# Two-layer decoder: attention, routed experts, ternary projections, hash experts, gated feed-forward

A Trainium2 kernel in raw Bass, and a series of changes to it. Each change is traced through the code, then its result is given.

The kernel takes four sequences of 256 tokens through two attention layers, a mixture of experts after the first, hash-routed experts after the second, and a ternary gated feed-forward. Each engine runs its own instruction list, and counted semaphores are the only order between engines. The vector engine takes norm statistics into `mv`, gpsimd turns them into `rstd`, and a running turn number (`head`, `context`, `router`, `tail`, then 5 * B upward) fixes the count that each side waits for. The tensor engine transposes and multiplies into the eight PSUM banks of `ps`, and the scalar and vector engines copy the results out. In the final feed-forward bank 6 is shared by `rounded_turned` and `down`, while banks 0 to 5 hold gate and up products in rotation.

## The inputs

The reference program's inputs, by name, type and shape:

~~~text
x: float32 [4, 256, 256]
ctx_2048: float32 [4, 256, 256]
itok_BxS_13_99985: int32 [4, 256]
L0_attn_Wqkv: float32 [256, 768]
L0_attn_Wo: float32 [256, 256]
L0_ffn_Wg: float32 [16, 256]
L0_ffn_W1: float32 [16, 176, 256]
L0_ffn_W3: float32 [16, 176, 256]
L0_ffn_W2: float32 [16, 256, 176]
L0_ffn_Ws1: float32 [352, 256]
L0_ffn_Ws3: float32 [352, 256]
L0_ffn_Ws2: float32 [256, 352]
L1_attn_w_qkv: float32 [768, 256]
L1_attn_w_proj: float32 [256, 256]
L1_ffn_w_gate: float32 [1024, 256]
L1_ffn_w_up: float32 [1024, 256]
L1_ffn_w_down: float32 [256, 1024]
L1_ffn_ln_weight: float32 [1024]
~~~

## The kernel

This version passes the check below. Parts that the changes do not touch are left out, as marked.

~~~python
from contextlib import ExitStack
import numpy as np
import concourse.bass as bass
from concourse import mybir
ALU = mybir.AluOpType
ACT = mybir.ActivationFunctionType
AX = mybir.AxisListType
F32 = mybir.dt.float32
F16 = mybir.dt.float16
BF16 = mybir.dt.bfloat16
I32 = mybir.dt.int32
U32 = mybir.dt.uint32
RADD = bass.bass_isa.ReduceOp.add
RMAX = bass.bass_isa.ReduceOp.max
P = 128
B, S, D = 4, 256, 256
T = B * S
KT = D // P
JT = S // P
H, HD = 16, 16
G4 = H // 4
QKV = 3 * D
INTER, E0 = 176, 16
SHARED = 2 * INTER
MOE_ROWS = E0 * INTER + SHARED
MOE_TILES = -(-MOE_ROWS // P)
MOE_PAD = MOE_TILES * P
E1, F1 = 4, 256
HASH_TILES = E1 * F1 // P
VOCAB = 12500
INNER = 1024
LN_EPS, RMS_EPS = 1e-5, 1e-6
ROUND = 12582912.0
# ... lines 34 to 36 left out
MASKED = -1e30
MAX_BANKS = (2, 4, 0)
W_COLS = KT * MOE_PAD
W_SLICE = W_COLS // B
TERN = 2048
C_ID, C_QK, C_KQ, C_COS, C_SIN, C_SELH, C_PAD = 0, P, 2 * P, 3 * P, 3 * P + 32, 3 * P + 64, 3 * P + 80
C_COLS = C_PAD + 12
# ... lines 44 to 70 left out
    def __init__(self, sem, per):
        self.sem, self.per = sem, per
    def at(self, turn, k):
        return turn * self.per + k
def decoder(nc, x, tok, w0, wg, ctxT, w1, w3, w2, tern, lnw, const, ident16, sel0, sel1, out):
    ctx = ExitStack()
    with ctx:
# ... lines 78 to 86 left out
        def sig(name, per=1):
            return Signal(ctx.enter_context(nc.semaphore(name)), per)
# ... lines 89 to 216 left out
        ps = ctx.enter_context(nc.psum_tensor("ps", [P, 8, 512], F32))
        def bank16(n, dt=F16):
            return ps[:, n, :].bitcast(dt)
# ... lines 220 to 314 left out
        xb = xs[:, :, :].rearrange("p (b j) d -> p b j d", b=B)
        def head(it):
            b = it % B
            return (b if b < 2 else 3 * b - 3) if it < B else 3 * B + (2 * b - 1 if b else 0)
        def context(b):
            return 3 * b + 2 if b < B - 1 else 3 * B - 2
        def router(b):
            return 3 * b + 4 if b < B - 2 else 2 * b + B + 1
        def tail(b):
            return 3 * B + (2 * b + 2 if b < B - 1 else 2 * B - 1)
        def q_head(b):
            return B + (2 * b - 1 if b else 0)
# ... lines 327 to 329 left out
        def _(sp):
            sp.dma_start(xb[:, 0:1], x_v[:, 0:1]).then_inc(d_x.sem, 16)
            sp.dma_start(cst[:, :], const).then_inc(d_c.sem, 16)
            sp.dma_start(w0s[:, 0:KT * QKV], w0[:, 0:KT * QKV]).then_inc(d_wqkv.sem, 16)
            sp.dma_start(id16[:, :], ident16).then_inc(d_c.sem, 16)
            sp.dma_start(xb[:, 1:B], x_v[:, 1:B]).then_inc(d_rest.sem, 16)
            sp.dma_start(w0s[:, KT * QKV:2048], w0[:, KT * QKV:2048]).then_inc(d_w0.sem, 16)
            sp.dma_start(w0s[:, 2048:2080], wg).then_inc(d_w0.sem, 16)
            sp.dma_start(cs[:, :, :, :], ctxT).then_inc(d_ctx.sem, 16)
            sp.dma_start(sel1s[:, :], sel1).then_inc(d_sel.sem, 16)
            sp.dma_start(tki[:, :], tok).then_inc(d_sel.sem, 16)
            sp.wait_ge(w0_lo.sem, 2)
            def load_slices(b):
                for n, w in enumerate((w1, w3, w2)):
                    sp.dma_start(stage[:, n, :], w[:, bass.ds(b * W_SLICE, W_SLICE)]).then_inc(d_wst.sem, 16)
            load_slices(0)
            with sp.Fori(1, B) as b:
                sp.wait_ge(wst_lo.sem, b * 3)
                load_slices(b)
            sp.wait_ge(av_ok.sem, av_ok.at(B - 2, 4))
            sp.dma_start(sel0s[:, :], sel0).then_inc(d_sel0.sem, 16)
            sp.wait_ge(wst_lo.sem, 3 * B)
            for n in range(4):
                if n >= 2:
                    sp.wait_ge(abs_ok.sem, n - 1)
                sp.dma_start(tstage[:, n % 2, :], tern[:, n * TERN:(n + 1) * TERN]).then_inc(d_abs[n % 2].sem, 16)
            for n in range(4):
                sp.wait_ge(abs_ok.sem, n + 3 if n < 2 else 4)
                if n >= 2:
                    sp.wait_ge(tern_q.sem, n - 1)
                sp.dma_start(tstage[:, n % 2, :], tern[:, n * TERN:(n + 1) * TERN]).then_inc(d_ts[n % 2].sem, 16)
            sp.wait_ge(x_ok.sem, 2 * B + 2)
            sp.dma_start(lnwb[:, :], lnw[None, :].to_broadcast([P, INNER])).then_inc(d_lnw.sem, 16)
            with sp.Fori(0, B) as b:
                sp.wait_ge(f_add.sem, 2 * b + 2)
                sp.dma_start(out_v[:, bass.ds(b, 1)], xb[:, bass.ds(b, 1)]).then_inc(d_out.sem, 16)
            sp.wait_ge(d_out.sem, 16 * B)
        @block.gpsimd
        def _(g):
            def rsqrt_ln(ln):
                g.wait_ge(veps.sem, ln + 1)
                g.tensor_tensor(rstd[:, :], ve[:, :], half[:, 0:2], ALU.pow).then_inc(rstd_ok.sem, 1)
            def split_lo(b, n):
                g.wait_ge(wst_hi.sem, wst_hi.at(b, n + 1))
                g.tensor_tensor(wl[n][:, bass.ds(b * W_SLICE, W_SLICE)], stage[:, n, :],
                                wh[n][:, bass.ds(b * W_SLICE, W_SLICE)], ALU.subtract).then_inc(wst_lo.sem, 1)
            g.memset(half[:, 0:2], -0.5)
            g.memset(half[:, 2:8], -1.0)
            g.memset(half[:, 10:11], RMS_EPS)
            for vt in vts:
                g.memset(vt[:, :, :, :], 0.0)
            g.memset(qst[:, :, :, 48:64], 0.0)
            g.memset(kst[:, :, :, 48:64], 0.0)
            g.memset(zero16[:, :], 0.0)
            g.memset(mtok[:, :, :, :], 0.0)
            g.memset(ctk[:, :, :], 1.0).then_inc(k_pool.sem, 1)
            g.wait_ge(k_pool.sem, 1)
            for vt in vts:
                g.memset(vt[:, :, :, HD:HD + 1], 1.0).then_inc(k_pool.sem, 1)
            rsqrt_ln(head(0))
            g.wait_ge(c_amax.sem, 1)
            g.partition_all_reduce(cam2[:, :], cam[:, :], P, RMAX).then_inc(c_all.sem, 1)
# ... lines 392 to 394 left out
            g.tensor_tensor(cl[:, :, :, :], cs[:, :, :, :], ch[:, :, :, :], ALU.subtract).then_inc(c_lo.sem, 1)
            rsqrt_ln(head(1))
            for b in range(B):
                if b:
                    rsqrt_ln(router(b - 1))
                split_lo(b, 0)
                split_lo(b, 1)
                rsqrt_ln(context(b))
                if b < B - 2:
                    rsqrt_ln(head(b + 2))
                split_lo(b, 2)
            rsqrt_ln(router(B - 1))
            n = 0
            g.wait_ge(abs_ok.sem, B)
            g.wait_ge(cw_ok.sem, B + 1)
            g.partition_all_reduce(aall[:, :], asum[:, :], P, RADD).then_inc(p_step.sem, 1)
            g.wait_ge(p_step.sem, 1)
            g.tensor_tensor(wsc[:, 2:5], aall[:, 2:8:2], aall[:, 3:8:2], ALU.add).then_inc(p_step.sem, 1)
            g.wait_ge(p_step.sem, 2)
            g.tensor_scalar(wms[:, 2:5], wsc[:, 2:5], 1.0 / (INNER * D), 1e-5, ALU.mult, ALU.max)
            g.tensor_scalar(wms[:, 0:1], aall[:, 0:1], 1.0 / (QKV * D), 1e-5, ALU.mult, ALU.max)
            g.tensor_scalar(wms[:, 1:2], aall[:, 1:2], 1.0 / (D * D), 1e-5, ALU.mult, ALU.max).then_inc(p_step.sem, 1)
            g.wait_ge(p_step.sem, 3)
            g.tensor_tensor(winv[:, :], wms[:, :], half[:, 2:7], ALU.pow).then_inc(p_step.sem, 1)
            g.wait_ge(p_step.sem, 4)
            rsqrt_ln(head(B))
            step = 4
            for n in range(4):
                g.wait_ge(d_ts[n % 2].sem, 16 * (n // 2 + 1))
                parts = [(0, QKV * KT, 0), (QKV * KT, TERN, 1)] if n == 0 else [(0, TERN, n + 1)]
                w = tstage[:, n % 2, :]
                for a, z, k in parts:
                    g.tensor_scalar(w[:, a:z], w[:, a:z], winv[:, k:k + 1], ROUND, ALU.mult, ALU.add).then_inc(p_step.sem, 1)
                step += len(parts)
                g.wait_ge(p_step.sem, step)
                g.tensor_scalar(w, w, ROUND - 1.0, ROUND + 1.0, ALU.max, ALU.min).then_inc(p_step.sem, 1)
                step += 1
                g.wait_ge(p_step.sem, step)
                g.tensor_scalar(wt[:, n, :], w, -ROUND, None, ALU.add).then_inc(tern_q.sem, 1)
            rsqrt_ln(head(B + 1))
            for b in range(B):
                rsqrt_ln(tail(b))
                if b < B - 2:
                    rsqrt_ln(head(B + b + 2))
            rsqrt_ln(5 * B)
            g.wait_ge(d_lnw.sem, 16)
            for t in range(2 * B):
                b, j = divmod(t, 2)
                if j == 0 and b < B - 1:
                    rsqrt_ln(5 * B + b + 1)
                if t >= 2:
                    g.wait_ge(f_q.sem, t - 1)
                for c in range(2):
                    g.wait_ge(f_h.sem, f_h.at(t, c + 1))
                    g.tensor_tensor(fw[:, j, c * 512:(c + 1) * 512], fh[:, j, c * 512:(c + 1) * 512],
                                    lnwb[:, c * 512:(c + 1) * 512], ALU.mult).then_inc(f_w.sem, 1)
                g.wait_ge(f_sq.sem, t + 1)
                g.tensor_tensor(sse[:, j:j + 1], ssq[:, j:j + 1], half[:, 10:11], ALU.add).then_inc(p_step.sem, 1)
                g.wait_ge(p_step.sem, step + t + 1)
                g.tensor_tensor(rms[:, j:j + 1], sse[:, j:j + 1], half[:, 0:1], ALU.pow).then_inc(f_p.sem, 1)
        @block.tensor
        def _(pe):
# ... lines 457 to 480 left out
            def stack(it, u):
                if u == 0:
                    pe.wait_ge(qk_st.sem, qk_st.at(it, 2))
                    pe.wait_ge(v_ok.sem, v_ok.at(it, 2))
                if u == 2:
                    pe.wait_ge(st_a.sem, st_a.at(it, 1))
                if u == 3:
                    pe.wait_ge(st_d.sem, st_d.at(it, 1))
                src = (qst, kst)[u % 2]
                for pair in range(4):
                    for j in range(JT):
                        h = 8 * (u // 2) + 2 * pair
                        mm = pe.transpose(bank16(6 + u % 2)[:, pair * S + j * P:pair * S + (j + 1) * P],
                                          src[:, j, h:h + 2, :].rearrange("p h c -> p (h c)"), id16[:, :])
                mm.then_inc(st_T.sem, 1)
# ... lines 496 to 571 left out
            def first_turn(it):
                if it < B:
                    turn32(y, y_ok.sem, head(it) + 1)
                else:
                    turn16(q_head(it - B))
            def project(it, j):
                if j == 0:
                    pe.wait_ge(f_lo.sem if it < B else q_ev.sem, (head(it) if it < B else q_head(it - B)) + 1)
                else:
                    pe.wait_ge(rope_ok.sem, rope_ok.at(it, 1))
                    pe.wait_ge(v_ok.sem, v_ok.at(it, 1))
                lh = lambda kt: yTh[:, kt, j * P:(j + 1) * P]
                ll = lambda kt: yTl[:, kt, j * P:(j + 1) * P]
                for bank, a, z in ((6, 0, 512), (7, 512, QKV)):
                    if it < B:
                        mm = three(ps[:, bank, 0:z - a], lh, ll, lambda kt: W(w0h, kt, a, z), lambda kt: W(w0l, kt, a, z))
                    else:
                        for kt in range(KT):
                            mm = pe.matmul(ps[:, bank, 0:z - a], lh(kt), wt[:, 0, kt * QKV + a:kt * QKV + z],
                                           start=(kt == 0), stop=(kt == 1))
                mm.then_inc(qkv_ok.sem, 1)
# ... lines 593 to 608 left out
            def phase_a(it, more, router_of=None):
                scores_exp(it, 0)
                if more:
                    if it > B:
                        pe.wait_ge(f_lo.sem, 3 * B + it - B)
                    elif 0 < it < B:
                        pe.wait_ge(x_ok.sem, 2 * it)
                    first_turn(it + 1)
                scores_exp(it, 1)
# ... lines 618 to 654 left out
            def phase_b0(b, more):
# ... lines 656 to 671 left out
                if b == 0:
                    pe.wait_ge(c_done.sem, 1)
                pe.wait_ge(q_ev.sem, b + 1)
                for j in range(JT):
                    for kt in range(KT):
# ... lines 677 to 681 left out
            def phase_b1(b, more):
# ... lines 683 to 685 left out
                next_scores(it, more, (4,))
                pe.wait_ge(q_ev.sem, q_output(b) + 1)
                for j in range(JT):
                    for kt in range(KT):
# ... lines 690 to 695 left out
                turn32(yr, y_ok.sem, tail(b) + 1)
            def experts(half_, tiles, first, gate, up, down, sel, weights, sums_read=None, between=()):
                t0 = half_ * 512
                def inner(p, par, read):
# ... lines 700 to 712 left out
                def spread(p, par):
                    pe.matmul(ps[:, 6 + par, :], sel(p, par), weights[:, t0:t0 + 512],
                              start=True, stop=True).then_inc(e_c.sem, 1)
                def outer(p, par, done, last):
                    pe.wait_ge(e_lo.sem, done)
# ... lines 718 to 732 left out
                if sums_read:
                    pe.wait_ge(x_ok.sem, sums_read)
                for k in range(2):
                    pe.matmul(ps[:, k, :], zero16[:, 0:P], zero16[:, :], start=True, stop=False, skip_group_check=True)
                with pe.Fori(1, tiles // 2) as p:
                    for par in range(2):
                        inner(p, par, 2 * p + (first + par - 1))
                        outer(p - 1, par, 2 * p + (first + par - 1), False)
                last = tiles // 2
                if tiles % 2:
                    inner(last, 0, first + tiles - 2)
                for i in range(2 * last - 2, tiles):
                    outer(i // 2, i % 2, first + i + 1, i == tiles - 1)
            pe.wait_ge(d_c.sem, 32)
            W = lambda t, kt, a, z: t[:, kt * QKV + a:kt * QKV + z]
            WO = lambda t, kt: t[:, 1536 + kt * D:1536 + (kt + 1) * D]
            WG = lambda t, kt: t[:, 2048 + kt * E0:2048 + (kt + 1) * E0]
            first_turn(0)
            pe.wait_ge(w0_lo.sem, 1)
            project(0, 0)
            project(0, 1)
            pe.wait_ge(t_ok.sem, 1)
            for n in range(2 * B):
                mm = pe.transpose(bank16(5)[0:E1, n * P:(n + 1) * P], toh[:, n, :], id16[:, :])
            mm.then_inc(t_T.sem, 1)
            for u in range(4):
                stack(0, u)
            pe.wait_ge(k_dve.sem, 1)
            pe.wait_ge(k_pool.sem, 3)
            pe.wait_ge(cw_ok.sem, 1)
            for n in range(6):
                scores_max(0, n)
            maxima_turned(0)
            for b in range(B):
                phase_a(b, b < B - 1, b - 1 if b else None)
# ... lines 768 to 773 left out
            pe.wait_ge(d_sel0.sem, 16)
            for half_ in range(2):
                experts(half_, MOE_TILES, half_ * MOE_TILES,
                        lambda a, kt, p, par: (wh, wl)[a][0][:, bass.ds(p * 256 + (kt * MOE_PAD + par * P), P)],
                        lambda a, kt, p, par: (wh, wl)[a][1][:, bass.ds(p * 256 + (kt * MOE_PAD + par * P), P)],
                        lambda a, p, par: (wh, wl)[a][2][:, bass.ds(p * 512 + par * D, D)],
                        lambda p, par: sel0s[:, bass.ds(p * 256 + par * P, P)], cT, 2 * B + 1 if half_ else None,
                        () if half_ else (lambda: router_norm_turned(B - 1), last_routed))
            pe.wait_ge(tern_q.sem, 4)
            first_turn(B)
            for j in range(JT):
                project(B, j)
            for u in range(4):
                stack(B, u)
# ... lines 788 to 795 left out
            for half_ in range(2):
                experts(half_, HASH_TILES, 2 * MOE_TILES + half_ * HASH_TILES,
                        lambda a, kt, p, par: cflat[a][:, bass.ds(p * 512 + (kt * D + par * P), P)], None,
                        lambda a, p, par: cflat[a][:, bass.ds(p * 512 + par * D, D)],
                        lambda p, par: sel1s[:, bass.ds(p * 256 + par * P, P)], cT1, 3 * B + 3 if half_ else None)
            def gate_up(t):
                b, j = divmod(t, 2)
                pe.wait_ge(q_ev.sem, 3 * B + b + 1)
                for c in range(2):
                    u = 2 * t + c
                    if u >= 3:
                        pe.wait_ge(f_h.sem, u - 2)
                    for w in range(2):
                        for kt in range(KT):
                            mm = pe.matmul(ps[:, 2 * (u % 3) + w, :], fyT[:, b % 2, kt, j * P:(j + 1) * P],
                                           wt[:, 1 + w, kt * INNER + c * 512:kt * INNER + (c + 1) * 512],
                                           start=(kt == 0), stop=(kt == 1))
                        mm.then_inc(f_gu.sem, 1)
            def rounded_turned(b):
                pe.wait_ge(q_ok.sem, 3 * B + b + 1)
                for kt in range(KT):
                    for j in range(JT):
                        mm = pe.transpose(bank16(6)[:, kt * S + j * P:kt * S + (j + 1) * P],
                                          qq[:, j, kt * P:(kt + 1) * P], id16[:, :])
                mm.then_inc(q_T.sem, 1)
            def down(t):
                b, j = divmod(t, 2)
                pe.wait_ge(f_q.sem, t + 1)
                pe.wait_ge(q_ev.sem, 3 * B + min((t + 1) // 2 + 2, B))
                for c in range(8):
                    mm = pe.transpose(bank16(6)[:, c * P:(c + 1) * P], fq[:, j, c * P:(c + 1) * P], id16[:, :])
                mm.then_inc(f_qT.sem, 1)
                if t:
                    pe.wait_ge(f_add.sem, t)
                pe.wait_ge(f_ev.sem, t + 1)
                for c in range(8):
                    mm = pe.matmul(ps[:, 7, 0:D], fqT[:, j, c, :], wt[:, 3, c * D:(c + 1) * D],
                                   start=(c == 0), stop=(c == 7))
                mm.then_inc(f_dn.sem, 1)
            pe.wait_ge(x_ok.sem, 3 * B + 4)
            rounded_turned(0)
            gate_up(0)
            for t in range(2 * B):
                if t < 2 * B - 1:
                    gate_up(t + 1)
                if t % 2 == 0 and t < 2 * B - 2:
                    rounded_turned(t // 2 + 1)
                if t:
                    down(t - 1)
            down(2 * B - 1)
        @block.scalar
        def _(act):
            first_cols = KT * QKV
            def split_hi(turn, dst, bank=7):
                act.wait_ge(fT.sem, turn + 1)
                act.activation(dst, ps[:, bank, :].rearrange("p (k t) -> p k t", k=KT), ACT.Copy).then_inc(f_hi.sem, 1)
            def quantised(turn):
                act.wait_ge(q_T.sem, turn + 1)
                act.activation(yTh[:, :, :], bank16(7)[:, 0:KT * S].rearrange("p (k t) -> p k t", k=KT),
                               ACT.Copy).then_inc(q_ev.sem, 1)
            def stacks(it, j):
                act.wait_ge(rope_ok.sem, rope_ok.at(it, j + 1))
                q = rr[:, j, 0:D].rearrange("p (h c) -> p h c", h=H)
                k = rr[:, j, D:2 * D].rearrange("p (h c) -> p h c", h=H)
                act.activation(vts[it % 2][:, j, :, 0:HD], ps[:, 7, 0:D].rearrange("p (h c) -> p h c", h=H), ACT.Copy,
                               scale=1.0 if it < B else scal[:, j:j + 1]).then_inc(v_ok.sem, 1)
                for slot in range(2):
                    act.activation(qst[:, j, :, slot * HD:(slot + 1) * HD], q, ACT.Copy)
                    last = act.activation(kst[:, j, :, 2 * slot * HD:(2 * slot + 1) * HD], k, ACT.Copy)
                last.then_inc(qk_hi.sem, 1)
            def turned_queries(it, u):
                act.wait_ge(st_T.sem, st_T.at(it, 2 * u + 1))
                act.activation(qTs[it % 2][:, 4 * u:4 * u + 4, :], bank16(6)[:, :].rearrange("p (a t) -> p a t", a=4),
                               ACT.Copy).then_inc(st_a.sem, 1)
            def maxima_high(it):
                act.wait_ge(mx_ok.sem, mx_ok.at(it, 12))
                for j in range(JT):
                    last = act.activation(mtok[:, j, :, 0:H], nmx[:, j, None, :].to_broadcast([P, 2, H]), ACT.Copy)
                last.then_inc(m_hi.sem, 1)
# ... lines 875 to 885 left out
            def first_turn(it):
                if it < B:
                    split_hi(head(it), yTh[:, :, :])
                else:
                    quantised(q_head(it - B))
# ... lines 891 to 904 left out
            def phase_a(it, more, router_of=None):
# ... lines 906 to 917 left out
                if more:
                    stacks(it + 1, 0)
                exponentials(it, 4)
                if more:
                    stacks(it + 1, 1)
                exponentials(it, 5)
                if it == 0:
# ... lines 925 to 931 left out
            def start(it):
                if it == 0:
                    act.wait_ge(d_wqkv.sem, 16)
                    act.activation(w0h[:, 0:first_cols], w0s[:, 0:first_cols], ACT.Copy).then_inc(w0_hi.sem, 1)
                first_turn(it)
                if it == 0:
                    act.wait_ge(d_w0.sem, 32)
                    act.activation(w0h[:, first_cols:], w0s[:, first_cols:], ACT.Copy).then_inc(w0_hi.sem, 1)
                    act.wait_ge(k_pool.sem, 3)
                stacks(it, 0)
                stacks(it, 1)
                if it == 0:
                    act.wait_ge(t_T.sem, 1)
                    act.activation(cT1[:, :], bank16(5)[0:E1, 0:T], ACT.Copy).then_inc(cw_ok.sem, 1)
                for u in range(2):
                    turned_queries(it, u)
                maxima_high(it)
                maxima_turned(it)
            start(0)
            for b in range(B):
                more = b < B - 1
                phase_a(b, more, b - 1 if b else None)
                split_hi(context(b), yTh[:, :, :])
                if b:
# ... lines 956 to 971 left out
            def tile(n, par, recycled):
# ... lines 973 to 977 left out
                act.activation(hh[:, par, :], hc[:, par, :], ACT.Copy).then_inc(e_hi.sem, 1)
            def experts(tiles, first, parts=()):
                for par in range(2):
                    tile(first + par, par, first > 0)
                    if par < len(parts):
                        magnitudes(parts[par])
                with act.Fori(1, tiles // 2) as p:
                    for par in range(2):
                        tile(2 * p + (first + par), par, True)
                if tiles % 2:
                    tile(first + tiles - 1, 0, True)
                for part in parts[2:]:
                    magnitudes(part)
# ... lines 991 to 993 left out
            for b in range(B):
# ... lines 995 to 1000 left out
                split_hi(3 * B + b, yah[:, :, b * S:(b + 1) * S])
            for half_ in range(2):
                experts(HASH_TILES, 2 * MOE_TILES + half_ * HASH_TILES)
            def rounded_turned(b):
                act.wait_ge(q_T.sem, 3 * B + b + 1)
                act.activation(fyT[:, b % 2, :, :], bank16(6)[:, 0:KT * S].rearrange("p (k t) -> p k t", k=KT),
                               ACT.Copy).then_inc(q_ev.sem, 1)
            def silu(t, c):
                b, j = divmod(t, 2)
                u = 2 * t + c
                act.wait_ge(f_gu.sem, f_gu.at(u, 1))
                act.activation(fs[:, j, c * 512:(c + 1) * 512], ps[:, 2 * (u % 3), :], ACT.Silu,
                               scale=gg[:, b % 2, 0, j:j + 1]).then_inc(f_sil.sem, 1)
            def squares(t):
                j = t % 2
                act.wait_ge(f_h.sem, f_h.at(t, 2))
                act.activation(fsq[:, j, :], fh[:, j, :], ACT.Square, scale=float(INNER) ** -0.5,
                               accum_out=ssq[:, j:j + 1]).then_inc(f_sq.sem, 1)
            def down(t):
                act.wait_ge(f_qT.sem, t + 1)
                act.activation(fqT[:, t % 2, :, :], bank16(6)[:, :].rearrange("p (c t) -> p c t", c=8),
                               ACT.Copy).then_inc(f_ev.sem, 1)
            rounded_turned(0)
            silu(0, 0)
            silu(0, 1)
            for t in range(2 * B):
                more = t < 2 * B - 1
                if more:
                    silu(t + 1, 0)
                squares(t)
                if more:
                    silu(t + 1, 1)
                if t % 2 == 0 and t < 2 * B - 2:
                    rounded_turned(t // 2 + 1)
                if t:
                    down(t - 1)
            down(2 * B - 1)
        @block.vector
        def _(dve):
            start, count = [0], [0]
            sites = [0]
            def alone():
                dve.tensor_copy(idle[:, sites[0]:sites[0] + 1], cst[:, 0:1])
                sites[0] += 1
# ... lines 1045 to 1048 left out
            TT, TS = dve.tensor_tensor, dve.tensor_scalar
# ... lines 1050 to 1053 left out
            def to_e4m3_part(out16, src, e, m, part):
                if part == 0:
                    return TS(e.bitcast(U32), src.bitcast(U32), 0x7F800000, None, ALU.bitwise_and)
                if part == 1:
                    return TS(m, e, FP8_LEAST, FP8_ROUND, ALU.max, ALU.mult)
                if part == 2:
                    return TT(e, src, m, ALU.add)
                return TT(out16, e, m, ALU.subtract)
            def moments_of(ln, b):
                for j in range(JT):
                    last = dve.bn_stats(st[:, j, :], tile_of(b, j))
                last.then_inc(stats.sem, 1)
                dve.wait_ge(stats.sem, ln + 1)
                for j in range(JT):
                    last = dve.bn_aggr(mv[:, j, :], st[:, j, :])
                last.then_inc(moments.sem, 1)
                dve.wait_ge(moments.sem, ln + 1)
                TS(ve[:, :], mv[:, :, 1], LN_EPS, None, ALU.add).then_inc(veps.sem, 1)
            def normalised(ln, b, dst=y):
                dve.wait_ge(rstd_ok.sem, ln + 1)
                for j in range(JT):
                    last = TS(dst[:, j, :], tile_of(b, j), mv[:, j, 0:1], rstd[:, j:j + 1], ALU.subtract, ALU.mult)
                last.then_inc(y_ok.sem, 1)
                dve.wait_ge(y_ok.sem, ln + 1)
            def tile_of(b, j):
                return xs[:, bass.ds(2 * b + j, 1), :].rearrange("p a d -> p (a d)")
            def constants_made():
                dve.wait_ge(d_c.sem, 32)
                dve.tensor_copy(idb[:, :], ident)
                dve.tensor_copy(mask_qk[:, :, :], cst[:, None, C_QK:C_QK + P].to_broadcast([P, 4, P]))
                dve.tensor_copy(mask_kq[:, :, :], cst[:, None, C_KQ:C_KQ + P].to_broadcast([P, 4, P]))
                dve.tensor_copy(gm[:, :, 4:12], cst[:, None, C_PAD:C_PAD + 8].to_broadcast([P, JT, 8]))
                dve.tensor_copy(mk[:, :, 16:20], cst[:, None, C_PAD:C_PAD + 4].to_broadcast([P, JT, 4]))
                dve.tensor_copy(selh[:, :, :], cst[:, C_SELH:C_SELH + H, None].to_broadcast([P, H, P])).then_inc(k_dve.sem, 1)
            def token_experts():
                dve.wait_ge(d_sel.sem, 32)
                dve.memset(tge[:, :, 0:1], 1.0)
                dve.memset(tge[:, :, E1:E1 + 1], 0.0)
                link(dve.tensor_copy(tkf[:, :], tki[:, :]))
                for e in range(1, E1):
                    last = TS(tge[:, :, e], tkf[:, :], float(e * (VOCAB // E1)), None, ALU.is_ge)
                link(last)
                TT(toh[:, :, :], tge[:, :, 0:E1], tge[:, :, 1:E1 + 1], ALU.subtract).then_inc(t_ok.sem, 1)
            def first_weights_low(part):
                a, z = ((0, KT * QKV), (KT * QKV, 2080))[part]
                dve.wait_ge(w0_hi.sem, part + 1)
                TT(w0l[:, a:z], w0s[:, a:z], w0h[:, a:z], ALU.subtract).then_inc(w0_lo.sem, 1)
            flat = lambda t: t[:, :, :, :].rearrange("p e k d -> p (e k d)")
            def context_amax():
                dve.wait_ge(d_ctx.sem, 16)
                dve.tensor_reduce(cam[:, :], blocks(cs), AX.X, ALU.max, apply_absolute_value=True).then_inc(c_amax.sem, 1)
            def context_scaled():
                dve.wait_ge(c_all.sem, 1)
# ... lines 1107 to 1117 left out
            def split_lo(turn, dst, high, bank=7):
                dve.wait_ge(f_hi.sem, turn + 1)
                TT(dst, ps[:, bank, :].rearrange("p (k t) -> p k t", k=KT), high, ALU.subtract).then_inc(f_lo.sem, 1)
            def int8(src, scales):
# ... lines 1122 to 1130 left out
                link(last)
                TS(qq[:, :, :], qf[:, :, :], -ROUND, 127.0, ALU.add, ALU.min).then_inc(q_ok.sem, 1)
            def low_parts(it, j):
                dve.wait_ge(qk_hi.sem, qk_hi.at(it, j + 1))
# ... lines 1135 to 1142 left out
            def maximum(it, n):
# ... lines 1144 to 1146 left out
                for par in range(2):
                    dve.tensor_reduce(nmx[:, int(n % 3 > 0), first + par:first + 2 * heads:2],
                                      ps[:, MAX_BANKS[n % 3] + par, :].rearrange("p (h k) -> p h k", k=width),
                                      AX.X, ALU.max, negate=True).then_inc(mx_ok.sem, 1)
            def maxima_low(it):
                dve.wait_ge(m_hi.sem, m_hi.at(it, 1))
                for j in range(JT):
                    last = TT(mtok[:, j, :, H:2 * H], nmx[:, j, None, :].to_broadcast([P, 2, H]), mtok[:, j, :, 0:H], ALU.subtract)
                last.then_inc(m_lo.sem, 1)
# ... lines 1156 to 1158 left out
            def normal(it, grp):
# ... lines 1160 to 1165 left out
                last.then_inc(o_ok.sem, 1)
            def first_norm(it):
                normalised(head(it), it % B)
                if it >= B:
                    int8(y, [(scal[:, :], 0)])
            def first_low(it):
                if it < B:
                    split_lo(head(it), yTl[:, :, :], yTh[:, :, :])
            def queries_keys(it, j):
                dve.wait_ge(qkv_ok.sem, qkv_ok.at(it, j + 1))
                if it < B:
                    qk = ps[:, 6, :].rearrange("p (h c) -> p h c", c=HD)
                    cosb = cst[:, None, C_COS + HD * j:C_COS + HD * (j + 1)].to_broadcast([P, 2 * H, HD])
                    TT(rA[:, :].rearrange("p (h c) -> p h c", c=HD), qk, cosb, ALU.mult)
                    pairs = lambda t: t.rearrange("p (h c two) -> p h c two", c=HD // 2, two=2)
                    for s_ in range(2):
                        sinb = cst[:, C_SIN + HD * j:C_SIN + HD * (j + 1)].rearrange("p (c two) -> p c two", two=2)[:, None, :, s_]
                        last = TT(pairs(rB[:, :])[:, :, :, s_], pairs(ps[:, 6, :])[:, :, :, 1 - s_],
                                  sinb.to_broadcast([P, 2 * H, HD // 2]), ALU.mult)
                    link(last)
                    TT(rr[:, j, :], rA[:, :], rB[:, :], ALU.add).then_inc(rope_ok.sem, 1)
                else:
                    TS(rr[:, j, :], ps[:, 6, :], scal[:, j:j + 1], None, ALU.mult).then_inc(rope_ok.sem, 1)
                dve.wait_ge(rope_ok.sem, rope_ok.at(it, j + 1))
            def router_low(b):
                split_lo(router(b), yal[:, :, b * S:(b + 1) * S], yah[:, :, b * S:(b + 1) * S], bank=0)
            def router_scores(b):
                dve.wait_ge(lg_ok.sem, b + 1)
                lg = ps[:, 1, 0:2 * E0].rearrange("p (j e) -> p j e", j=JT)
                link(dve.tensor_reduce(lnm[:, :], lg, AX.X, ALU.max, negate=True))
                TT(lgt[:, :, :], lg, lnm[:, :, None].to_broadcast([P, JT, E0]), ALU.add).then_inc(lg_d.sem, 1)
            def router_groups(b):
                dve.wait_ge(lg_ex.sem, b + 1)
# ... lines 1199 to 1230 left out
            def phase_a(it, more, router_of=None):
# ... lines 1232 to 1266 left out
                if more:
                    turned_keys(it + 1, 1)
                if more and it >= B:
                    maximum(it + 1, 0)
                turned(it, 3)
                normal(it, 2)
                if it == 0:
                    context_rounded(3)
                if more and it >= B:
                    maximum(it + 1, 1)
                normal(it, 3)
# ... lines 1278 to 1280 left out
            def next_maxima(it, more, ns):
                for n in ns:
                    if more:
                        maximum(it + 1, n)
            def begin(it):
                if it == 0:
                    dve.wait_ge(d_x.sem, 16)
                    moments_of(0, 0)
                    constants_made()
                    normalised(0, 0)
                    first_weights_low(0)
                first_low(it)
                queries_keys(it, 0)
                if it == 0:
                    token_experts()
                    context_amax()
                queries_keys(it, 1)
                for j in range(JT):
                    low_parts(it, j)
                for u in range(2):
                    turned_keys(it, u)
                maximum(it, 0)
                moments_of(head(it + 1), 1)
                for n in range(1, 6):
                    maximum(it, n)
                maxima_low(it)
                first_norm(it + 1)
            xj = lambda b: xs[:, bass.ds(2 * b, 2), :]
            blocks = lambda t: t[:, :, :, :].rearrange("p e k (n c) -> p (e k n) c", n=2)
            begin(0)
            dve.wait_ge(d_rest.sem, 16)
            def phase_b0(b, more):
                split_lo(context(b), yTl[:, :, :], yTh[:, :, :])
                next_maxima(b, more, (0, 1))
                dve.wait_ge(att_ok.sem, b + 1)
                TT(xj(b), xj(b), ps[:, 6, :].rearrange("p (j d) -> p j d", j=JT), ALU.add).then_inc(x_ok.sem, 1)
                dve.wait_ge(x_ok.sem, 2 * b + 1)
                moments_of(context(b), b)
                next_maxima(b, more, (2,))
                normalised(context(b), b)
                four = lambda t: t[:, :, :].rearrange("p j (k c) -> p (j k) c", k=KT)
                link(dve.tensor_reduce(am[:, 0:4], four(y), AX.X, ALU.max, apply_absolute_value=True))
                link(TS(sf[:, 0:4], am[:, 0:4], 1e-4, None, ALU.max))
                TS(sd[:, 0:4], sf[:, 0:4], 1.0 / FP8_MAX, None, ALU.mult)
# ... lines 1325 to 1343 left out
                link(TT(xj(b), xj(b), rr[:, :, 0:D], ALU.add))
                TT(xj(b), xj(b), rr[:, :, D:2 * D], ALU.add).then_inc(x_ok.sem, 1)
                dve.wait_ge(x_ok.sem, 2 * b + 2)
            for b in range(B):
                phase_a(b, b < B - 1, b - 1 if b else None)
# ... lines 1349 to 1355 left out
            def tile(n, par, up):
# ... lines 1357 to 1364 left out
                TT(hl[:, par, :], hc[:, par, :], hh[:, par, :], ALU.subtract).then_inc(e_lo.sem, 1)
            def experts(tiles, first, up, half_):
                for par in range(2):
                    tile(first + par, par, up)
                with dve.Fori(1, tiles // 2) as p:
                    for par in range(2):
                        tile(2 * p + (first + par), par, up)
                if tiles % 2:
                    tile(first + tiles - 1, 0, up)
                dve.wait_ge(e_dn.sem, first + tiles)
                xh = xs[:, 4 * half_:4 * half_ + 4, :].rearrange("p n d -> p (n d)")
                TT(xh, xh, ps[:, 0:2, :].rearrange("p a c -> p (a c)"), ALU.add).then_inc(x_ok.sem, 1)
            experts(MOE_TILES, 0, True, 0)
            dve.wait_ge(x_ok.sem, 2 * B + 1)
            moments_of(head(B), 0)
            dve.wait_ge(p_step.sem, 4)
            first_norm(B)
            experts(MOE_TILES, MOE_TILES, True, 1)
            dve.wait_ge(x_ok.sem, 2 * B + 2)
            begin(B)
            for b in range(B):
                it, more = b + B, b < B - 1
                phase_a(it, more)
                int8(o, [(scal[:, :], 1)])
                next_maxima(it, more, (2, 3))
                dve.wait_ge(att_ok.sem, it + 1)
                for j in range(JT):
                    last = dve.scalar_tensor_tensor(tile_of(b, j), ps[:, 6, j * D:(j + 1) * D], scal[:, j:j + 1],
                                                    tile_of(b, j), ALU.mult, ALU.add)
                last.then_inc(x_ok.sem, 1)
                next_maxima(it, more, (4, 5))
                dve.wait_ge(x_ok.sem, b + (2 * B + 3))
                moments_of(tail(b), b)
                if more:
                    maxima_low(it + 1)
                normalised(tail(b), b, yr)
                if b < B - 2:
                    moments_of(head(it + 2), b + 2)
                if b < B - 2:
                    first_norm(it + 2)
                split_lo(3 * B + b, yal[:, :, b * S:(b + 1) * S], yah[:, :, b * S:(b + 1) * S])
            experts(HASH_TILES, 2 * MOE_TILES, False, 0)
            def rounded_norm(b):
                normalised(5 * B + b, b)
                int8(y, [(gg[:, b % 2, 0, :], 2), (gg[:, b % 2, 1, :], 3)])
            def hidden(t):
                b, j = divmod(t, 2)
                for c in range(2):
                    u = 2 * t + c
                    dve.wait_ge(f_gu.sem, f_gu.at(u, 2))
                    dve.wait_ge(f_sil.sem, u + 1)
# ... lines 1416 to 1418 left out
            def largest(t):
                j = t % 2
                dve.wait_ge(f_w.sem, f_w.at(t, 2))
                link(dve.tensor_reduce(ga[:, j:j + 1], fw[:, j, :], AX.X, ALU.max, apply_absolute_value=True))
            def rounded(t):
                j = t % 2
                one = slice(j, j + 1)
                dve.wait_ge(f_p.sem, t + 1)
                link(TS(gb[:, one], ga[:, one], rms[:, one], 1e-5, ALU.mult, ALU.max))
                TS(gf[:, one], gb[:, one], wms[:, 4:5], 1.0 / 127.0, ALU.mult, ALU.mult)
                link(dve.reciprocal(gc[:, one], gb[:, one]))
                link(TS(gd[:, one], gc[:, one], 127.0, rms[:, one], ALU.mult, ALU.mult))
                link(TS(ff[:, j, :], fw[:, j, :], gd[:, one], ROUND, ALU.mult, ALU.add))
                TS(fq[:, j, :], ff[:, j, :], -ROUND, 127.0, ALU.add, ALU.min).then_inc(f_q.sem, 1)
            def added(t):
                b, j = divmod(t, 2)
                dve.wait_ge(f_dn.sem, t + 1)
                dve.scalar_tensor_tensor(tile_of(b, j), ps[:, 7, 0:D], gf[:, j:j + 1], tile_of(b, j),
                                         ALU.mult, ALU.add).then_inc(f_add.sem, 1)
            dve.wait_ge(x_ok.sem, 3 * B + 3)
            moments_of(5 * B, 0)
            rounded_norm(0)
            experts(HASH_TILES, 2 * MOE_TILES + HASH_TILES, False, 1)
            dve.wait_ge(x_ok.sem, 3 * B + 4)
            for t in range(2 * B):
                b, j = divmod(t, 2)
                more = j == 0 and b < B - 1
                if more:
                    moments_of(5 * B + b + 1, b + 1)
                hidden(t)
                if t:
                    largest(t - 1)
                if more:
# ... lines 1452 to 1460 left out
def kernel(x, ctx_2048, itok_BxS_13_99985, L0_attn_Wqkv, L0_attn_Wo, L0_ffn_Wg, L0_ffn_W1, L0_ffn_W3, L0_ffn_W2,
# ... lines 1462 to 1490 left out
    args = {n: nc.dram_tensor(f"in_{n}", a.shape, mybir.dt.from_np(a.dtype), kind="ExternalInput").ap()
            for n, a in arrays.items()}
    out = nc.dram_tensor("out_x", (B, S, D), F32, kind="ExternalOutput").ap()
# ... lines 1494 to 1497 left out
~~~

## The check

Each version is built for the chip and then run in the instruction-level simulator with its race detector on. The run must end, and the outputs must be finite and agree with the reference within bounds. A version can fail by a data race (a PSUM bank conflict among them), a semaphore race, a deadlock, NaN or inf, wrong values, a read of memory that it has not written, or a refusal by the build. The simulator fills memory that was never written with NaN and refuses most reads of bytes that still belong to an earlier tile.

## Change 1, to the kernel above

~~~diff
--- before.py
+++ after.py
@@ -367,6 +367,8 @@
         @block.gpsimd
         def _(g):
             def rsqrt_ln(ln):
+                g.wait_ge(moments.sem, ln + 1)
+                g.tensor_tensor(ve[:, :], mv[:, :, 1], half[:, 8:10], ALU.add).then_inc(veps.sem, 1)
                 g.wait_ge(veps.sem, ln + 1)
                 g.tensor_tensor(rstd[:, :], ve[:, :], half[:, 0:2], ALU.pow).then_inc(rstd_ok.sem, 1)
             def split_lo(b, n):
@@ -375,6 +377,7 @@
                                 wh[n][:, bass.ds(b * W_SLICE, W_SLICE)], ALU.subtract).then_inc(wst_lo.sem, 1)
             g.memset(half[:, 0:2], -0.5)
             g.memset(half[:, 2:8], -1.0)
+            g.memset(half[:, 8:10], LN_EPS)
             g.memset(half[:, 10:11], RMS_EPS)
             for vt in vts:
                 g.memset(vt[:, :, :, :], 0.0)
@@ -417,7 +420,6 @@
             g.wait_ge(p_step.sem, 3)
             g.tensor_tensor(winv[:, :], wms[:, :], half[:, 2:7], ALU.pow).then_inc(p_step.sem, 1)
             g.wait_ge(p_step.sem, 4)
-            rsqrt_ln(head(B))
             step = 4
             for n in range(4):
                 g.wait_ge(d_ts[n % 2].sem, 16 * (n // 2 + 1))
@@ -431,13 +433,14 @@
                 step += 1
                 g.wait_ge(p_step.sem, step)
                 g.tensor_scalar(wt[:, n, :], w, -ROUND, None, ALU.add).then_inc(tern_q.sem, 1)
+            rsqrt_ln(head(B))
             rsqrt_ln(head(B + 1))
             for b in range(B):
                 rsqrt_ln(tail(b))
                 if b < B - 2:
                     rsqrt_ln(head(B + b + 2))
+            g.wait_ge(d_lnw.sem, 16)
             rsqrt_ln(5 * B)
-            g.wait_ge(d_lnw.sem, 16)
             for t in range(2 * B):
                 b, j = divmod(t, 2)
                 if j == 0 and b < B - 1:
@@ -821,7 +824,6 @@
             def down(t):
                 b, j = divmod(t, 2)
                 pe.wait_ge(f_q.sem, t + 1)
-                pe.wait_ge(q_ev.sem, 3 * B + min((t + 1) // 2 + 2, B))
                 for c in range(8):
                     mm = pe.transpose(bank16(6)[:, c * P:(c + 1) * P], fq[:, j, c * P:(c + 1) * P], id16[:, :])
                 mm.then_inc(f_qT.sem, 1)
@@ -832,14 +834,13 @@
                     mm = pe.matmul(ps[:, 7, 0:D], fqT[:, j, c, :], wt[:, 3, c * D:(c + 1) * D],
                                    start=(c == 0), stop=(c == 7))
                 mm.then_inc(f_dn.sem, 1)
-            pe.wait_ge(x_ok.sem, 3 * B + 4)
             rounded_turned(0)
             gate_up(0)
             for t in range(2 * B):
+                if t % 2 and t < 2 * B - 1:
+                    rounded_turned(t // 2 + 1)
                 if t < 2 * B - 1:
                     gate_up(t + 1)
-                if t % 2 == 0 and t < 2 * B - 2:
-                    rounded_turned(t // 2 + 1)
                 if t:
                     down(t - 1)
             down(2 * B - 1)
@@ -1025,13 +1026,13 @@
             silu(0, 1)
             for t in range(2 * B):
                 more = t < 2 * B - 1
+                if t % 2 and more:
+                    rounded_turned(t // 2 + 1)
                 if more:
                     silu(t + 1, 0)
                 squares(t)
                 if more:
                     silu(t + 1, 1)
-                if t % 2 == 0 and t < 2 * B - 2:
-                    rounded_turned(t // 2 + 1)
                 if t:
                     down(t - 1)
             down(2 * B - 1)
@@ -1067,8 +1068,6 @@
                 for j in range(JT):
                     last = dve.bn_aggr(mv[:, j, :], st[:, j, :])
                 last.then_inc(moments.sem, 1)
-                dve.wait_ge(moments.sem, ln + 1)
-                TS(ve[:, :], mv[:, :, 1], LN_EPS, None, ALU.add).then_inc(veps.sem, 1)
             def normalised(ln, b, dst=y):
                 dve.wait_ge(rstd_ok.sem, ln + 1)
                 for j in range(JT):
@@ -1289,6 +1288,9 @@
                     constants_made()
                     normalised(0, 0)
                     first_weights_low(0)
+                else:
+                    moments_of(head(it), 0)
+                    first_norm(it)
                 first_low(it)
                 queries_keys(it, 0)
                 if it == 0:
@@ -1374,12 +1376,9 @@
                 dve.wait_ge(e_dn.sem, first + tiles)
                 xh = xs[:, 4 * half_:4 * half_ + 4, :].rearrange("p n d -> p (n d)")
                 TT(xh, xh, ps[:, 0:2, :].rearrange("p a c -> p (a c)"), ALU.add).then_inc(x_ok.sem, 1)
-            experts(MOE_TILES, 0, True, 0)
-            dve.wait_ge(x_ok.sem, 2 * B + 1)
-            moments_of(head(B), 0)
+            for half_ in range(2):
+                experts(MOE_TILES, half_ * MOE_TILES, True, half_)
             dve.wait_ge(p_step.sem, 4)
-            first_norm(B)
-            experts(MOE_TILES, MOE_TILES, True, 1)
             dve.wait_ge(x_ok.sem, 2 * B + 2)
             begin(B)
             for b in range(B):
@@ -1403,7 +1402,10 @@
                 if b < B - 2:
                     first_norm(it + 2)
                 split_lo(3 * B + b, yal[:, :, b * S:(b + 1) * S], yah[:, :, b * S:(b + 1) * S])
-            experts(HASH_TILES, 2 * MOE_TILES, False, 0)
+            for half_ in range(2):
+                experts(HASH_TILES, 2 * MOE_TILES + half_ * HASH_TILES, False, half_)
+            dve.wait_ge(d_lnw.sem, 16)
+            dve.wait_ge(x_ok.sem, 3 * B + 4)
             def rounded_norm(b):
                 normalised(5 * B + b, b)
                 int8(y, [(gg[:, b % 2, 0, :], 2), (gg[:, b % 2, 1, :], 3)])
@@ -1435,11 +1437,8 @@
                 dve.wait_ge(f_dn.sem, t + 1)
                 dve.scalar_tensor_tensor(tile_of(b, j), ps[:, 7, 0:D], gf[:, j:j + 1], tile_of(b, j),
                                          ALU.mult, ALU.add).then_inc(f_add.sem, 1)
-            dve.wait_ge(x_ok.sem, 3 * B + 3)
             moments_of(5 * B, 0)
             rounded_norm(0)
-            experts(HASH_TILES, 2 * MOE_TILES + HASH_TILES, False, 1)
-            dve.wait_ge(x_ok.sem, 3 * B + 4)
             for t in range(2 * B):
                 b, j = divmod(t, 2)
                 more = j == 0 and b < B - 1
~~~

The change moves the `LN_EPS` add from the vector engine into `rsqrt_ln`, runs both expert halves before the norms that follow, issues `rounded_turned` on odd turns, and drops two tensor-engine waits. Two things are to be checked: whether the scalar engine has copied each `rounded_turned` result out of bank 6 before `down` overwrites it, and whether `q_ok` holds `rounded_turned(0)` and `gate_up(0)` until the expert sums are read.

With B = 4 the tensor engine issues `rounded_turned(0)`, `gate_up(0)`, `gate_up(1)`, then at t = 1 `rounded_turned(1)`, `gate_up(2)`, `down(0)`. `gate_up(2)` waits for `q_ev` at 3 * B + 2 = 14, and the scalar engine's copy out of `bank16(6)` makes that count. At t = 3 and t = 5, `gate_up(4)` and `gate_up(6)` wait for 15 and 16 ahead of `down(2)` and `down(4)`. The scalar loop copies on the same odd turns, before its own `down(t - 1)`. Each result has therefore left bank 6 before `down` writes there. `down(t)` itself waits for `f_ev` at t + 1, which frees the bank again.

`x_ok` stands at 8 after the first layer's attention, 10 after the MoE halves, 14 after the second layer's four adds, and 16 after both hash halves. The vector engine passes `dve.wait_ge(x_ok.sem, 3 * B + 4)`, and only then runs `rounded_norm(0)`, whose `int8` raises `q_ok` to 13. `rounded_turned(0)` waits for 13 and `gate_up(0)` follows it, so banks 0 and 1 have been read.

Verdict: it passes the check.

Result: the version passed the check.

## Change 2, to the kernel above

~~~diff
--- before.py
+++ after.py
@@ -367,6 +367,8 @@
         @block.gpsimd
         def _(g):
             def rsqrt_ln(ln):
+                g.wait_ge(moments.sem, ln + 1)
+                g.tensor_tensor(ve[:, :], mv[:, :, 1], half[:, 8:10], ALU.add).then_inc(veps.sem, 1)
                 g.wait_ge(veps.sem, ln + 1)
                 g.tensor_tensor(rstd[:, :], ve[:, :], half[:, 0:2], ALU.pow).then_inc(rstd_ok.sem, 1)
             def split_lo(b, n):
@@ -375,6 +377,7 @@
                                 wh[n][:, bass.ds(b * W_SLICE, W_SLICE)], ALU.subtract).then_inc(wst_lo.sem, 1)
             g.memset(half[:, 0:2], -0.5)
             g.memset(half[:, 2:8], -1.0)
+            g.memset(half[:, 8:10], LN_EPS)
             g.memset(half[:, 10:11], RMS_EPS)
             for vt in vts:
                 g.memset(vt[:, :, :, :], 0.0)
@@ -821,7 +824,6 @@
             def down(t):
                 b, j = divmod(t, 2)
                 pe.wait_ge(f_q.sem, t + 1)
-                pe.wait_ge(q_ev.sem, 3 * B + min((t + 1) // 2 + 2, B))
                 for c in range(8):
                     mm = pe.transpose(bank16(6)[:, c * P:(c + 1) * P], fq[:, j, c * P:(c + 1) * P], id16[:, :])
                 mm.then_inc(f_qT.sem, 1)
@@ -836,10 +838,10 @@
             rounded_turned(0)
             gate_up(0)
             for t in range(2 * B):
+                if t % 2 and t < 2 * B - 1:
+                    rounded_turned(t // 2 + 1)
                 if t < 2 * B - 1:
                     gate_up(t + 1)
-                if t % 2 == 0 and t < 2 * B - 2:
-                    rounded_turned(t // 2 + 1)
                 if t:
                     down(t - 1)
             down(2 * B - 1)
@@ -1025,13 +1027,13 @@
             silu(0, 1)
             for t in range(2 * B):
                 more = t < 2 * B - 1
+                if t % 2 and more:
+                    rounded_turned(t // 2 + 1)
                 if more:
                     silu(t + 1, 0)
                 squares(t)
                 if more:
                     silu(t + 1, 1)
-                if t % 2 == 0 and t < 2 * B - 2:
-                    rounded_turned(t // 2 + 1)
                 if t:
                     down(t - 1)
             down(2 * B - 1)
@@ -1067,8 +1069,6 @@
                 for j in range(JT):
                     last = dve.bn_aggr(mv[:, j, :], st[:, j, :])
                 last.then_inc(moments.sem, 1)
-                dve.wait_ge(moments.sem, ln + 1)
-                TS(ve[:, :], mv[:, :, 1], LN_EPS, None, ALU.add).then_inc(veps.sem, 1)
             def normalised(ln, b, dst=y):
                 dve.wait_ge(rstd_ok.sem, ln + 1)
                 for j in range(JT):
~~~

The change moves the `LN_EPS` add from `moments_of` into `rsqrt_ln`, issues `rounded_turned` on odd turns, and drops the `q_ev` wait from `down`. Two things are to be checked: whether `mv` stays unchanged from its `moments` count until `rsqrt_ln` has read it, and whether the scalar engine has copied each `rounded_turned` result out of bank 6 before `down` writes there.

`rsqrt_ln(ln)` waits for `moments` at ln + 1, adds `half[:, 8:10]`, now set to `LN_EPS`, to `mv[:, :, 1]`, and raises `veps`. The vector engine's own write and increment are gone, so `veps` gains one per turn. `rstd_ok` reaches ln + 1 only behind that `veps` wait, so after `mv` was read. On the vector engine `moments_of(head(it + 1), 1)` is followed by `first_norm(it + 1)`, `moments_of(context(b), b)` by `normalised(context(b), b)`, and `moments_of(tail(b), b)` by `normalised(tail(b), b, yr)`. `normalised` begins with `dve.wait_ge(rstd_ok.sem, ln + 1)`, so the next `bn_aggr` finds `mv` already read. The turns not named here keep that order too, since `normalised` reads `mv` itself and the starting kernel passes.

The tensor queue holds `rounded_turned(1)`, `gate_up(2)`, `down(0)` at t = 1, and the same shape with 2, 4, 2 at t = 3 and 3, 6, 4 at t = 5. The three `gate_up` calls wait for `q_ev` at 14, 15 and 16, counts made by the scalar copies out of bank 6. Each copy is over before the following `down`, and `down(t)` waits for `f_ev` at t + 1 before the bank is used again.

Verdict: it passes the check.

Result: the version passed the check.

## Change 3, on top of change 2

~~~diff
--- before.py
+++ after.py
@@ -834,7 +834,6 @@
                     mm = pe.matmul(ps[:, 7, 0:D], fqT[:, j, c, :], wt[:, 3, c * D:(c + 1) * D],
                                    start=(c == 0), stop=(c == 7))
                 mm.then_inc(f_dn.sem, 1)
-            pe.wait_ge(x_ok.sem, 3 * B + 4)
             rounded_turned(0)
             gate_up(0)
             for t in range(2 * B):
~~~

The change removes the tensor engine's wait on `x_ok` ahead of `rounded_turned(0)` and `gate_up(0)`. Two things are to be checked: whether the last reads of bank 6 by `experts` are over before `rounded_turned(0)` transposes into it, and whether the vector engine has added the last expert sums from banks 0 and 1 before `gate_up(0)` writes them.

The last `outer` of the second hash half waits for `e_lo` at first + 8, with first = 2 * 25 + 8 = 58, so 66. That is one count for each of the 66 tiles, raised by the closing line of the vector engine's `tile`. `rounded_turned(0)` is issued behind that wait, so bank 6 is not what decides.

Banks 0 and 1 are. In the version it starts from, the vector engine runs `rounded_norm(0)` before `experts(HASH_TILES, 2 * MOE_TILES + HASH_TILES, False, 1)`, so `q_ok` reaches 13 before the second half. Its last act is `TT(xh, xh, ps[:, 0:2, :]...)`, released by `e_dn` at 66, which raises `x_ok` to 16. The tensor engine, having issued its last `outer`, finds `q_ok` at 13, turns `qq`, gets `q_ev` 13 from the scalar copy, and starts `gate_up(0)` in bank 0 with `start=True`.

No remaining wait on that path depends on `x_ok` 16, so the write to bank 0 is unordered against the vector read. The Trainium skill's PSUM page describes such a pair, when the two overlap in time, as a collision that corrupts reads, so a run on a chip can go wrong too.

Verdict: it fails with a data race.

Result: the version failed with a data race.

~~~text
PsumBankConflict: PSUM bank conflict (core 0): PE WRITE(ps) and the earlier DVE READ(ps) both use PSUM bank 0, partitions 0-31, and nothing orders them: the earlier instruction is DVE instruction #951 and engine PE is only synchronized with DVE instructions through #950. Two engines may not access one 2048-byte PSUM bank within the same 32-partition quadrant at the same time, reads included and whether or not their bytes overlap (here partitions 0-127 on DVE and 0-127 on PE): the bank is one single-ported RAM per partition and the hardware does not arbitrate. On trn2 the NEFF runs to completion and NRT reports TRAINIUM_NC_ERROR_TYPE_PSUM_COLLISION (NRT_EXEC_COMPLETED_WITH_ERR, code 1004), a colliding read can return corrupted data and a colliding Activation or DVE write is mostly dropped; measured for every pairing of a PE write, an Activation read or write and a DVE read or write in one block, clean across quadrants and across banks. Order the two with a semaphore wait, or put them on different banks. (neuron-cc's scheduler fences such pairs, in a pass concourse does not run; Tile serializes the accesses to each PSUM bank.)
[cut]
~~~

## Change 4, on top of change 1

~~~diff
--- before.py
+++ after.py
@@ -753,11 +753,11 @@
             first_turn(0)
             pe.wait_ge(w0_lo.sem, 1)
             project(0, 0)
-            project(0, 1)
             pe.wait_ge(t_ok.sem, 1)
             for n in range(2 * B):
                 mm = pe.transpose(bank16(5)[0:E1, n * P:(n + 1) * P], toh[:, n, :], id16[:, :])
             mm.then_inc(t_T.sem, 1)
+            project(0, 1)
             for u in range(4):
                 stack(0, u)
             pe.wait_ge(k_dve.sem, 1)
@@ -837,10 +837,10 @@
             rounded_turned(0)
             gate_up(0)
             for t in range(2 * B):
-                if t % 2 and t < 2 * B - 1:
-                    rounded_turned(t // 2 + 1)
                 if t < 2 * B - 1:
                     gate_up(t + 1)
+                if t % 2 == 0 and t < 2 * B - 2:
+                    rounded_turned(t // 2 + 1)
                 if t:
                     down(t - 1)
             down(2 * B - 1)
@@ -1287,6 +1287,7 @@
                     moments_of(0, 0)
                     constants_made()
                     normalised(0, 0)
+                    token_experts()
                     first_weights_low(0)
                 else:
                     moments_of(head(it), 0)
@@ -1294,7 +1295,6 @@
                 first_low(it)
                 queries_keys(it, 0)
                 if it == 0:
-                    token_experts()
                     context_amax()
                 queries_keys(it, 1)
                 for j in range(JT):
@@ -1394,11 +1394,11 @@
                 next_maxima(it, more, (4, 5))
                 dve.wait_ge(x_ok.sem, b + (2 * B + 3))
                 moments_of(tail(b), b)
-                if more:
-                    maxima_low(it + 1)
                 normalised(tail(b), b, yr)
                 if b < B - 2:
                     moments_of(head(it + 2), b + 2)
+                if more:
+                    maxima_low(it + 1)
                 if b < B - 2:
                     first_norm(it + 2)
                 split_lo(3 * B + b, yal[:, :, b * S:(b + 1) * S], yah[:, :, b * S:(b + 1) * S])
~~~

The change moves the token transposes ahead of `project(0, 1)` and `token_experts` ahead of `first_weights_low(0)`, puts the tensor engine's `rounded_turned` on even turns, and moves `maxima_low` later. Two things are to be checked: whether the waits on `t_ok`, `v_ok` and `t_T` can all be met in the new order, and whether bank 6 keeps each `rounded_turned` result until the scalar engine copies it.

`token_experts` needs `d_sel` at 32, from two DMAs that the sync engine starts before its `sp.wait_ge(w0_lo.sem, 2)`, so `t_ok` rises. The tensor engine then transposes the tokens and raises `t_T`. `project(0, 1)` waits for `v_ok` at 1, which `stacks(0, 0)` gives. The scalar engine's `stacks(0, 1)` follows from that projection, and its `t_T` wait is already met. No circle forms.

In the feed-forward the tensor engine now issues, at t = 2, `gate_up(3)`, `rounded_turned(2)`, `down(1)`. `down(1)` waits only for `f_q` at 2 before transposing `fq` into bank 6, over the `qq` transposes. The scalar loop keeps odd turns: at t = 2 it runs `down(1)`, waiting for `f_qT` at 2, and only at t = 3 `rounded_turned(2)`, which copies `bank16(6)[:, 0:KT * S]` into `fyT`.

That copy always comes after the overwrite, so `fyT` for b = 2 holds columns of `fq`. `gate_up(4)` and `gate_up(5)` multiply them. `rounded_turned(3)` and `down(3)` at t = 4 repeat it for b = 3. Semaphores order every access, so the damage appears as wrong values in sequences 2 and 3.

Verdict: it gives wrong values.

Result: the version gave wrong values.

~~~text
output 0 (4, 256, 256): relative error 3.327e-01 (under 2e-2 is asked for); farthest at (2, 66, 162): 0.1412043571472168 for -4.401700496673584
~~~
